# Moving the "plus one" values and their rounded high halves from the start of attention into the last wide sweep on the scalar engine, with a new place for `v_hi` in the attention layout

A Trainium2 kernel in raw Bass, reviewed for correctness before it was run.

## The reference

~~~python
import numpy as np
import jax
import jax.numpy as jnp
def _softmax(x, axis=-1):
    return jax.nn.softmax(x, axis=axis)
def _gelu(x):
    return jax.nn.gelu(x, approximate=True)
def _silu(x):
    return jax.nn.silu(x)
def _sigmoid(x):
    return jax.nn.sigmoid(x)
def _layernorm(x, axis=-1, eps=1e-05):
    m = jnp.mean(x, axis=axis, keepdims=True)
    v = jnp.var(x, axis=axis, keepdims=True)
    return (x - m) / jnp.sqrt(v + eps)
def _scatter_add(tgt, idx, src, axis=0):
    return tgt.at[idx].add(src)
def _segment_sum(src, seg, n):
    return jax.ops.segment_sum(src, seg, n)
kernel_name = 'mk_adj_resnorm_d4_adj_r2_9172c1'
def setup_inputs(seed: int=0):
    np.random.seed(seed)
    _w = jnp.asarray
    def _rec_inputs():
        import jax
        import jax.numpy as jnp
        _gk = jax.random.key(seed)
        x = -0.000929 + 1 * jax.random.normal(jax.random.fold_in(_gk, 1), (4096, 128), jnp.float32)
        _w = (1.0 + jnp.arange(4096, dtype=jnp.float32)) ** (-0.5)
        _w = _w / _w.mean()
        _pij = jnp.clip(0.00390625 * _w[:, None] * _w[None, :], 0.0, 1.0)
        _a = jax.random.uniform(jax.random.fold_in(_gk, 2), (4096, 4096)) < _pij
        _a = jnp.logical_or(_a, jnp.eye(4096, dtype=bool))
        _af = _a.astype(jnp.float32)
        _af = _af * jax.random.uniform(jax.random.fold_in(_gk, 3), (4096, 4096), jnp.float32, 0.05, 1)
        adj = _af
        return (x, adj)
    x, adj = _rec_inputs()
    def _L0_gnn_setup():
        import jax, jax.numpy as jnp
        import numpy as np
        N = 4096
        F_IN = 128
        F_OUT = 128
        key = jax.random.key(seed)
        k1, k2, k3, k4, k5 = jax.random.split(key, 5)
        x = jax.random.normal(k1, (N, F_IN), dtype=jnp.float32)
        adj = jax.random.uniform(k2, (N, N), dtype=jnp.float32)
        kernel = jax.random.normal(k3, (F_IN, F_OUT), dtype=jnp.float32) * 0.05
        bias = jax.random.normal(k4, (F_OUT,), dtype=jnp.float32) * 0.05
        beta = jax.random.uniform(k5, (N,), dtype=jnp.float32)
        return {'x': x, 'adj': adj, 'kernel': kernel, 'bias': bias, 'beta': beta}
    _L0_gnn_all = _L0_gnn_setup()
    _L0_gnn_in = {k: v for k, v in _L0_gnn_all.items() if k in ('kernel', 'bias', 'beta')}
    del _L0_gnn_all
    def _L1_gnn_setup():
        import jax, jax.numpy as jnp
        import numpy as np
        N, D_IN, F1, F2, D_OUT = (5000, 128, 20, 20, 128)
        def _gcn(h, adj, W, b):
            return adj @ (h @ W) + b
        key = jax.random.key(seed)
        ks = jax.random.split(key, 8)
        x = jax.random.normal(ks[0], (N, D_IN), dtype=jnp.float32)
        adj = jax.random.uniform(ks[1], (N, N), dtype=jnp.float32)
        def glorot(k, fi, fo):
            s = 1.0 / np.sqrt(fi)
            return jax.random.uniform(k, (fi, fo), dtype=jnp.float32, minval=-s, maxval=s)
        W1 = glorot(ks[2], D_IN, F1)
        b1 = jnp.zeros((F1,), jnp.float32)
        W2 = glorot(ks[3], F1, F2)
        b2 = jnp.zeros((F2,), jnp.float32)
        W3 = glorot(ks[4], F2, D_OUT)
        b3 = jnp.zeros((D_OUT,), jnp.float32)
        return {'x': x, 'adj': adj, 'W1': W1, 'b1': b1, 'W2': W2, 'b2': b2, 'W3': W3, 'b3': b3}
    _L1_gnn_all = _L1_gnn_setup()
    _L1_gnn_in = {k: v for k, v in _L1_gnn_all.items() if k in ('W1', 'b1', 'W2', 'b2', 'W3', 'b3')}
    del _L1_gnn_all
    def _L2_gnn_setup():
        import jax, jax.numpy as jnp
        import numpy as np
        OVERFLOW_MARGIN = 1e-08
        N, D, OUT = (4096, 128, 128)
        key = jax.random.key(seed)
        k1, k2, k3 = jax.random.split(key, 3)
        values = jax.random.normal(k1, (N, D), dtype=jnp.float32)
        adjacency = jax.random.uniform(k2, (N, N), dtype=jnp.float32)
        W = jax.random.normal(k3, (D, OUT), dtype=jnp.float32) * 0.05
        b = jnp.zeros((OUT,), dtype=jnp.float32)
        return {'values': values, 'adjacency': adjacency, 'W': W, 'b': b}
    _L2_gnn_all = _L2_gnn_setup()
    _L2_gnn_in = {k: v for k, v in _L2_gnn_all.items() if k in ('W', 'b')}
    del _L2_gnn_all
    def _L3_gnn_setup():
        import jax, jax.numpy as jnp
        import numpy as np
        N = 4096
        D = 128
        def _xavier(key, shape):
            fan_in, fan_out = shape
            limit = float(np.sqrt(6.0 / (fan_in + fan_out)))
            return jax.random.uniform(key, shape, jnp.float32, -limit, limit)
        key = jax.random.key(seed)
        kH, kA, k1, k2, k3, k4 = jax.random.split(key, 6)
        return {'H': jax.random.normal(kH, (N, D), jnp.float32), 'adj': jax.random.uniform(kA, (N, N), jnp.float32), 'W_l': _xavier(k1, (D, D)), 'W_r': _xavier(k2, (D, D)), 'W_h': _xavier(k3, (D, D)), 'W_g': _xavier(k4, (D, D)), 'gamma': jnp.zeros((1,), jnp.float32)}
    _L3_gnn_all = _L3_gnn_setup()
    _L3_gnn_in = {k: v for k, v in _L3_gnn_all.items() if k in ('W_l', 'W_r', 'W_h', 'W_g', 'gamma')}
    del _L3_gnn_all
    return {'x': x, 'adj': adj, 'L0_gnn_kernel': _L0_gnn_in['kernel'], 'L0_gnn_bias': _L0_gnn_in['bias'], 'L0_gnn_beta': _L0_gnn_in['beta'], 'L1_gnn_W1': _L1_gnn_in['W1'], 'L1_gnn_b1': _L1_gnn_in['b1'], 'L1_gnn_W2': _L1_gnn_in['W2'], 'L1_gnn_b2': _L1_gnn_in['b2'], 'L1_gnn_W3': _L1_gnn_in['W3'], 'L1_gnn_b3': _L1_gnn_in['b3'], 'L2_gnn_W': _L2_gnn_in['W'], 'L2_gnn_b': _L2_gnn_in['b'], 'L3_gnn_W_l': _L3_gnn_in['W_l'], 'L3_gnn_W_r': _L3_gnn_in['W_r'], 'L3_gnn_W_h': _L3_gnn_in['W_h'], 'L3_gnn_W_g': _L3_gnn_in['W_g'], 'L3_gnn_gamma': _L3_gnn_in['gamma']}
def reference(x, adj, L0_gnn_kernel, L0_gnn_bias, L0_gnn_beta, L1_gnn_W1, L1_gnn_b1, L1_gnn_W2, L1_gnn_b2, L1_gnn_W3, L1_gnn_b3, L2_gnn_W, L2_gnn_b, L3_gnn_W_l, L3_gnn_W_r, L3_gnn_W_h, L3_gnn_W_g, L3_gnn_gamma):
    import jax
    import jax.numpy as jnp
    def _L0_gnn_ref(x, adj, kernel, bias, beta):
        import jax, jax.numpy as jnp
        import numpy as np
        N = 4096
        F_IN = 128
        F_OUT = 128
        inv_deg = 1.0 / (jnp.sum(adj, axis=1) + beta)
        agg = adj @ x + beta[:, None] * x
        out = inv_deg[:, None] * agg @ kernel + bias
        return out
    def _L1_gnn_ref(x, adj, W1, b1, W2, b2, W3, b3):
        import jax, jax.numpy as jnp
        import numpy as np
        N, D_IN, F1, F2, D_OUT = (5000, 128, 20, 20, 128)
        def _gcn(h, adj, W, b):
            return adj @ (h @ W) + b
        h = jax.nn.relu(_gcn(x, adj, W1, b1))
        h = jax.nn.relu(_gcn(h, adj, W2, b2))
        h = jax.nn.relu(_gcn(h, adj, W3, b3))
        return jax.nn.relu(h + x)
    def _L2_gnn_ref(values, adjacency, W, b):
        import jax, jax.numpy as jnp
        import numpy as np
        OVERFLOW_MARGIN = 1e-08
        N, D, OUT = (4096, 128, 128)
        fc_sc = values @ W + b
        d = jnp.sum(adjacency, axis=1)
        d_inv_sqrt = 1.0 / (jnp.sqrt(d) + OVERFLOW_MARGIN)
        laplacian = adjacency * d_inv_sqrt[:, None] * d_inv_sqrt[None, :]
        return laplacian @ fc_sc
    def _L3_gnn_ref(H, adj, W_l, W_r, W_h, W_g, gamma):
        import jax, jax.numpy as jnp
        import numpy as np
        N = 4096
        D = 128
        def _xavier(key, shape):
            fan_in, fan_out = shape
            limit = float(np.sqrt(6.0 / (fan_in + fan_out)))
            return jax.random.uniform(key, shape, jnp.float32, -limit, limit)
        H_l = H @ W_l
        H_r = H @ W_r
        S = H_l @ H_r.T
        beta = jax.nn.softmax(S, axis=-1)
        B = beta @ H
        O = B @ W_h @ W_g
        return adj @ H + gamma * O
    x = _layernorm(x + _L0_gnn_ref(x, adj, L0_gnn_kernel, L0_gnn_bias, L0_gnn_beta), axis=-1)
    x = _layernorm(x + _L1_gnn_ref(x, adj, L1_gnn_W1, L1_gnn_b1, L1_gnn_W2, L1_gnn_b2, L1_gnn_W3, L1_gnn_b3), axis=-1)
    x = _layernorm(x + _L2_gnn_ref(x, adj, L2_gnn_W, L2_gnn_b), axis=-1)
    x = _layernorm(x + _L3_gnn_ref(x, adj, L3_gnn_W_l, L3_gnn_W_r, L3_gnn_W_h, L3_gnn_W_g, L3_gnn_gamma), axis=-1)
    return x
_drawn_inputs = setup_inputs
def setup_inputs(seed=0):
    import zlib
    import numpy as np
    out = dict(_drawn_inputs(seed))
    spreads = {'L1_gnn_b1': (0.0, 0.1),
     'L1_gnn_b2': (0.0, 0.8),
     'L1_gnn_b3': (0.0, 0.8),
     'L2_gnn_b': (0.0, 0.1)}
    factors = {'L0_gnn_beta': 8.0}
    for name, (base, spread) in spreads.items():
        noise = np.random.default_rng([zlib.crc32(name.encode()), seed]).standard_normal(out[name].shape)
        drawn = base * np.exp(spread * noise) if base else spread * noise
        out[name] = jnp.asarray(drawn.astype(out[name].dtype))
    for name, factor in factors.items():
        out[name] = (out[name] * factor).astype(out[name].dtype)
    return out
~~~

## The kernel before

This version passed the check below.

Parts that the change does not touch are left out, as marked.

~~~python
from contextlib import ExitStack
import numpy as np
from collections import namedtuple
import concourse.bass as bass
from concourse import mybir
F32 = mybir.dt.float32
F32R = mybir.dt.float32r
ALU = mybir.AluOpType
ACT = mybir.ActivationFunctionType
AX_X = mybir.AxisListType.X
P = 128
N = 4096
D = 128
H = 20
HA = H + 1
NB = N // P
CB = 4
CW = CB * P
NC = NB // CB
GB = 2
NG = NB // GB
TW = GB * CW
NSWEEP = 6
NARROW = (1, 2, 3)
FLAT = (0, 1, 2, 3)
S4, S5 = 4, 5
RAW = 8
HL = 4
XP = 4
EPS = 1e-5
SQRT_GUARD = 1e-8
GQ = N // CW
KP = NB // 2
PW = 2 * CW
NT = GQ * KP
SUB_AT = 18
EXP_AT = 19
LAG = 21
RING = 22
SPLIT = tuple(k for k in range(KP) if k % 4)
HALF = tuple(range(1, KP, 2))
SPLIT_PAIRS = [n for n in range(NT) if n % KP in (SPLIT if n // KP < GQ - 2 else HALF)]
NPH = 3
NSPLIT = len(SPLIT)
STAGES = {
# ... lines 46 to 55 left out
ORDER = (tuple(range(NC)), tuple(reversed(range(NC))), tuple(range(NC)), tuple(reversed(range(NC))))
AHEAD = (1, 2, 2)
LATE = (0, 1, 2, 3)
FILL = {4: (4, 5), 5: (5,)}
KEPT = tuple((c, c + 1) if c + 1 < NC else (c, c - 1) for c in range(NC))
# ... lines 61 to 103 left out
ITEMS, T_WIDE = plan()
PLAIN = [[n for n, i in enumerate(ITEMS[0, c]) if not i.fused] for c in range(NC)]
PLAIN_SPLIT = (0, 4, 5, 5, 5, 5, 4, 2)
# ... lines 107 to 110 left out
SPLIT_LIST = [(c, n) for c in range(NC) for n in SPLIT_0[c]]
# ... lines 112 to 122 left out
T_FIRST = sum(not i.kept for c in range(NC) for i in ITEMS[0, c])
# ... lines 124 to 127 left out
STORES = [(s, r) for s in FLAT for r in range(NC) if any(i.fused for i in ITEMS[s, r])]
# ... lines 129 to 134 left out
def build(nc, adj_s, x_dram, beta_in, ident_in, comb_in, w, out):
    with ExitStack() as ctx:
        def sb(name, shape, dt=F32, on=ctx):
            return on.enter_context(nc.sbuf_tensor(name, shape, dt))
        def bank(name):
            return ctx.enter_context(nc.psum_tensor(name, [P, CW], F32))
# ... lines 141 to 193 left out
            with ExitStack() as narrow:
                kept_e = sb("kept_e", [P, 4, TW], F32, narrow)
            with ExitStack() as early:
                x_hi = sb("x_hi", [P, NB * D], F32R, early)
            st5_hi = sb("st5_hi", [P, NB * D], F32R, swp)
            with ExitStack() as early:
                x_lo = sb("x_lo", [P, NB * D], F32R, early)
            with ExitStack() as narrow:
                kept_late = sb("kept_late", [P, 4, TW], F32, narrow)
            st5_lo = sb("st5_lo", [P, NB * D], F32R, swp)
            sums = sb("sums", [P, NC, CW], F32, swp)
            at = sb("at", [P, CW], F32, swp)
            xb = sb("xb", [P, CW], F32, swp)
            xt = sb("xt", [P, CW], F32, swp)
            xs = sb("xs", [P, CW], F32, swp)
            bx = sb("bx", [P, CW], F32, swp)
            rsum = sb("rsum", [P, TW], F32, swp)
        with ExitStack() as att:
            k_hi = sb("k_hi", [P, N - CW], F32R, att)
            k_lo = sb("k_lo", [P, N - CW], F32R, att)
            p_hi = sb("p_hi", [P, NPH, PW], F32R, att)
            v_hi = sb("v_hi", [P, NSPLIT, 2 * D], F32R, att)
            peak = sb("peak", [P, PW], F32, att)
            folded_peak = sb("folded_peak", [P, CW], F32, att)
            with ExitStack() as plain:
                ring = sb("ring", [P, RING, PW], F32, plain)
            ring_lo = sb("ring_lo", [P, RING, PW], F32R, att)
            bt = sb("bt", [P, CW], F32, att)
            q_hi = sb("q_hi", [P, 2, CW], F32R, att)
            q_lo = sb("q_lo", [P, 2, CW], F32R, att)
            k0_hi = sb("k0_hi", [P, CW], F32R, att)
            k0_lo = sb("k0_lo", [P, CW], F32R, att)
            m4, lrec, lg = (sb(n, [P, CB], F32, att) for n in ("m4", "lrec", "lg"))
            stats_a = sb("stats_a", [P, CB, 6], F32, att)
            ve_a, std_a, rstd_a, nmr_a = (sb(n, [P, NB], F32, att) for n in ("ve_a", "std_a", "rstd_a", "nmr_a"))
        h_b = rsum[:, 0:NB * H]
        row_folded = sums[:, 0, :]
        row_picker = comb[:, H:HA]
        w_t = bx
        w_qk, w_hg = k0, w_l2
        acc01 = ctx.enter_context(nc.psum_tensor("acc01", [P, PW], F32))
        acc = [acc01[:, 0:CW], acc01[:, CW:PW]]
        rs01 = ctx.enter_context(nc.psum_tensor("rs01", [P, PW], F32))
        e0, e1 = bank("e0"), bank("e1")
        e23 = ctx.enter_context(nc.psum_tensor("e23", [P, PW], F32))
        e2, e3 = e23[:, 0:CW], e23[:, CW:PW]
        ahead = [rs01[:, 0:CW], rs01[:, CW:PW]]
        free_banks = (e0, e1)
        def sem(name):
            return ctx.enter_context(nc.semaphore(name))
# ... lines 244 to 256 left out
        S = {k: sem(f"s_{k}") for k in STAGES}
        (wt_mm, wt_done, wt_mean, wt_scaled, wt_centred, qk_mm, qk_done, q_mm, q_hi_done,
# ... lines 259 to 261 left out
         fin_std, fin_rc, fin_nmr, fin_x, fin_xa, l_mm, wq_hi_done, wq_lo_done) = (sem(n) for n in (
# ... lines 263 to 266 left out
            "fin_std fin_rc fin_nmr fin_x fin_xa l_mm wq_hi_done wq_lo_done").split())
        def cols(t, c, width=CW):
            return t[:, c * width:(c + 1) * width] if isinstance(c, int) else t[:, bass.ds(c * width, width)]
        def blocks(ap, n=CB):
            return ap.rearrange("p (b f) -> p b f", b=n)
        def spread(ap, n=CB, width=D):
            return ap.unsqueeze(2).broadcast_to([P, n, width])
        def over_blocks(ap, n=CB):
            return ap.unsqueeze(1).broadcast_to([P, n, D])
        def chunks(eng, step):
            for s in range(NSWEEP):
# ... lines 278 to 283 left out
                with eng.Fori(0, (NC - 2) // 2) as i:
                    step(s, i * 2 + 2, 0)
                    step(s, i * 2 + 3, 1)
        def first(c):
            return isinstance(c, int) and c == 0
        def before(s, c):
# ... lines 290 to 368 left out
        TURNED = {r: [q for q in range(NC) if (q + 1 if q > 3 else q + 2) == r] for r in range(NC)}
        S4_PREPARED = {0: 2, 1: 1, 14: 0}
        LN_PARTS = ((0, NB - CB), (NB - CB, NB))
        ACT_FIRST, DVE_FIRST, ACT_SECOND = (0, 6), (6, 20), (20, NB - CB)
        DVE_LAST, ACT_LAST = (NB - CB, NB - 2), (NB - 2, NB)
        RESULT = (ACT_FIRST + ("fin_xa", 1), DVE_FIRST + ("fin_x", 1), ACT_SECOND + ("fin_xa", 2),
# ... lines 375 to 406 left out
        def _(sp):
# ... lines 408 to 439 left out
            first_of_1 = min(i.seq for r in range(NC) for i in ITEMS[1, r] if not i.kept)
            def step(s, c, par):
                if s in FLAT:
                    flat(s, c)
# ... lines 444 to 454 left out
        def _(pool):
            pool.wait_ge(first_in, 16 * len(consts_first))
            pool.wait_ge(x_in[0], 16)
            def keep_old_x(s, c):
                if s == 5:
                    if first(c):
                        pool.wait_ge(S[summed(4)], done(summed(4), 4, NC - 1))
                    else:
                        pool.wait_ge(S["xfin"], done("xfin", 5, c) - 1)
                        pool.wait_ge(S["mm1"], done("mm1", 5, c) - 1)
                    pool.wait_ge(S["norm"], done("norm", 4, NC - 1))
                else:
                    if not (s == 0 and first(c)):
                        pool.wait_ge(S[summed(s)], done(summed(s), s, c) - 1)
                    if s in (3, 4) and first(c):
                        pool.wait_ge(S["norm"], done("norm", {3: 0, 4: 3}[s], NC - 1))
                alone(pool)
                if s == 0 and first(c):
                    pool.wait_ge(const_in, n_const)
                if s == 0:
                    nc.gpsimd.tensor_tensor(blocks(xb[:, :]), blocks(cols(x, c)), over_blocks(bias0[:, :]),
                                            ALU.add).then_inc(S["xb"], 1)
                else:
                    nc.gpsimd.tensor_copy(xb[:, :], cols(x, row(s, c))).then_inc(S["xb"], 1)
            def first_row(c):
                for n in range(NG):
                    if n == 1 and c > 0:
                        if c == 1:
                            for part in range(1, XP):
                                pool.wait_ge(x_in[part], 16)
                        keep_old_x(0, c - 1)
                    if n == 5:
                        if c > 0:
                            pool.wait_ge(pe_acc, c)
                            alone(pool)
                        nc.gpsimd.tensor_tensor(blocks(bx[:, :]), blocks(cols(x, c)), spread(cols(beta, c, CB)),
                                                ALU.mult).then_inc(S["bx"], 1)
            def step(s, c, par):
                if s == 0:
                    first_row(c)
                    return
                ps, pc = before(s, c)
                if ps in STAGES["xb"]:
                    keep_old_x(ps, pc)
            chunks(pool, step)
            keep_old_x(5, NC - 1)
            def add_one(j):
                part = cols(x, j, 2 * CW)
                nc.gpsimd.tensor_tensor(blocks(part, NC), blocks(part, NC),
                                        ones_f[:, :].unsqueeze(1).broadcast_to([P, NC, D]),
                                        ALU.add).then_inc(v1_done, 1)
            def values_lo(j):
                k = SPLIT[j]
                pool.wait_ge(vh_done, j + 1)
                if k % 2 == 0:
                    pool.wait_ge(q_mm, 1)
                    pool.wait_ge(k_lo_done, 2)
                nc.gpsimd.tensor_tensor(value_lo(k), x[:, 2 * k * D:2 * (k + 1) * D],
                                        v_hi[:, j, :].bitcast(F32), ALU.subtract).then_inc(vl_done, 1)
            def weights_lo(n):
                m = split_no(n)
                pool.wait_ge(ph_done, m + 1)
                nc.gpsimd.tensor_tensor(ring_lo[:, n % RING, :], slot(n), p_hi[:, m % NPH, :].bitcast(F32),
                                        ALU.subtract).then_inc(pl_done, 1)
            pool.wait_ge(pe_tile, tile_no(S5, NC - 1, NG - 1) + 1)
            pool.wait_ge(S["xb"], done("xb", 5, NC - 1))
            for j in range(NC // 2):
                add_one(j)
            for j in range(min(NSPLIT, 9)):
                values_lo(j)
            for n in range(NT):
                if 9 <= n + 7 < NSPLIT:
                    values_lo(n + 7)
                if n in SPLIT_PAIRS:
                    weights_lo(n)
        @block.scalar
        def _(act):
            def stationary_hi(d):
                act.wait_ge(S["vw"], done("vw", 3, ORDER[3].index(d)))
                nc.scalar.activation(cols(st_hi, d), cols(v, d), ACT.Copy).then_inc(st_hi_done, 1)
            def stationary5_hi(d):
                act.wait_ge(S["norm"], done("norm", 4, d))
                nc.scalar.activation(cols(st5_hi, d), cols(x, d), ACT.Copy).then_inc(st5_hi_done, 1)
            def evacuate(s, c, par):
                if s in NARROW:
                    return
                if s == 0:
                    act.wait_ge(pe_acc, c + 1)
                else:
                    act.wait_ge(pe_tile, tile_no(s, c, NG - 1) + 1)
                if not (s == 0 and first(c)):
                    act.wait_ge(S["mm1"], done("mm1", s, c) - 1)
                nc.scalar.activation(at[:, :], acc[par][:, :], ACT.Copy).then_inc(S["at"], 1)
            def store_ahead(s, r):
                if (s, r) not in STORES:
                    return
                wait_row(act, s, r)
                if s > 0:
                    act.wait_ge(S["at"], done("at", s, r))
                nc.scalar.activation(sums[:, row(s, r), :], ahead[r % 2], ACT.Copy).then_inc(sums_done, 1)
            def second(s, c):
                if s == 0:
                    act.wait_ge(S["mm1"], done("mm1", s, c))
                    nc.scalar.activation(sq[:, :], e1[:, 0:CB], ACT.Sqrt).then_inc(S["sq"], 1)
                elif s in (1, 2):
                    act.wait_ge(S["mm1"], done("mm1", s, c))
                    nc.scalar.activation(xt[0:H, :], e2[0:H, :], ACT.Relu,
                                         bias=(b1 if s == 1 else b2)[:, 0:1]).then_inc(S["h1"], 1)
                elif s == 5:
                    act.wait_ge(S["mm1"], done("mm1", s, c))
                    nc.scalar.activation(cols(v, c), e2[:, :], ACT.Copy).then_inc(S["ht"], 1)
            def deviation(s, c):
                if s in STAGES["std"]:
# ... lines 568 to 577 left out
            def transposed(s, c):
                if s in STAGES["xt"]:
                    act.wait_ge(S["tx"], done("tx", s, c))
                    if not (s == 0 and first(c)):
                        act.wait_ge(S["mu"], done("mu", s, c) - 1)
                    nc.scalar.activation(xt[:, :], e2[:, :], ACT.Copy).then_inc(S["xt"], 1)
            def next_h(s, c):
                if s in STAGES["uw"]:
# ... lines 586 to 589 left out
                    nc.scalar.activation(h_blocks(s + 1, row(s, c)), blocks(e3[:, 0:CB * H]),
                                         ACT.Copy).then_inc(S["uw"], 1)
            def operand_hi(part):
                act.wait_ge(x_in[part], 16)
                nc.scalar.activation(cols(x_hi, part, NB * D // XP), cols(x, part, NB * D // XP),
                                     ACT.Copy).then_inc(x_hi_done, 1)
            def first_row(c):
                for n, i in enumerate(ITEMS[0, c]):
                    if c == 0 and n % (NG // XP) == 0:
                        operand_hi(n * XP // NG)
                    if n in SPLIT_0[c]:
                        u = split_no_0(c, n)
                        wait_tile(act, 0, c, i)
                        if u >= HL:
                            act.wait_ge(pe_tile, SPLIT_AT[SPLIT_LIST[u - HL]])
                        nc.scalar.activation(t0_hi[:, u % HL, :], tile_of(0, c, i), ACT.Copy).then_inc(hi_done, 1)
                    if c == 0:
                        if n == 4:
# ... lines 608 to 647 left out
            def step(s, c, par):
# ... lines 649 to 652 left out
                    flat(s, c)
                    return
                ps, pc = before(s, c)
                for g in range(NG):
                    if s == S4 and first(c) and g in S4_PREPARED:
                        stationary_hi(S4_PREPARED[g])
                    if s == S4 and g == 3 and not (isinstance(c, int) and c < 2):
                        stationary5_hi(c - 2)
                    if s == S5 and first(c) and g in (3, 13):
                        stationary5_hi(NC - 2 if g == 3 else NC - 1)
                    k = slot_no(s, c, g)
                    act.wait_ge(raw_in[k], landed(s, c, g))
                    if not (s == S4 and first(c) and g < HL):
                        act.wait_ge(pe_tile, tile_no(s, c, g) - (HL - 1))
                    nc.scalar.activation(t_hi[:, g % HL, :], raw[:, k, :], ACT.Copy).then_inc(hi_done, 1)
                    if g == 2:
                        evacuate(ps, pc, 1 - par)
                    if g == 4:
                        second(ps, pc)
                    if s == 5 and g == 6 and not (isinstance(c, int) and c < 2):
                        keys_hi(pc)
                    if g == 8:
                        deviation(ps, pc)
                    if g == 10:
                        normalise(ps, pc)
                    if g == 12:
                        transposed(ps, pc)
                if s == 5 and first(c):
                    act.wait_ge(wt_mm, 1)
                    nc.scalar.activation(w_t[:, 0:3 * D], e1[:, 0:3 * D], ACT.Copy).then_inc(wt_done, 1)
                if s == 5 and isinstance(c, int) and c == 1:
                    act.wait_ge(qk_mm, 1)
                    nc.scalar.activation(wq_hi[:, :], e1[:, 0:D], ACT.Copy).then_inc(wq_hi_done, 1)
                    nc.scalar.activation(w_qk[:, :], e1[:, 0:D], ACT.Copy)
                    nc.scalar.activation(w_hg[:, :], e1[:, D:2 * D], ACT.Copy).then_inc(qk_done, 1)
                    nc.scalar.activation(k0_hi[:, :], cols(v, 0), ACT.Copy).then_inc(k_hi_done, 1)
                    query_hi(0)
            def keys_hi(c):
                act.wait_ge(S["ht"], done("ht", 5, c))
                nc.scalar.activation(cols(k_hi, c - 1), cols(v, c), ACT.Copy).then_inc(k_hi_done, 1)
            def query_hi(i):
                act.wait_ge(q_mm, i + 1)
                nc.scalar.activation(q_hi[:, i % 2, :], query_bank(i)[:, :], ACT.Copy).then_inc(q_hi_done, 1)
            for dst, src in consts_first:
                nc.scalar.dma_start(dst[:, :], src).then_inc(first_in, 16)
            chunks(act, step)
            evacuate(5, NC - 1, 1)
            def values_hi(j):
                k = SPLIT[j]
                act.wait_ge(v1_done, 2 * k * D // (2 * CW) + 1)
                nc.scalar.activation(v_hi[:, j, :], x[:, 2 * k * D:2 * (k + 1) * D], ACT.Copy).then_inc(vh_done, 1)
            def exponent(n):
                act.wait_ge(subbed, n + 1)
                nc.scalar.activation(slot(n), slot(n), ACT.Exp).then_inc(exped, 1)
                if n in SPLIT_PAIRS:
                    m = split_no(n)
                    act.wait_ge(exped, n + 1)
                    if m >= NPH:
                        act.wait_ge(pv_mm, SPLIT_PAIRS[m - NPH] + 1)
                    nc.scalar.activation(p_hi[:, m % NPH, :], slot(n), ACT.Copy).then_inc(ph_done, 1)
            def copy_scores(t):
                act.wait_ge(s_mm, t + 1)
                if t >= RING:
                    act.wait_ge(pv_mm, t - RING + 1)
                nc.scalar.activation(slot(t), score_bank(t)[:, :], ACT.Copy).then_inc(s_copied, 1)
            def evacuate_weighted(i):
                act.wait_ge(pv_mm, (i + 1) * KP)
                if i > 0:
                    act.wait_ge(out_mm, i)
                nc.scalar.activation(bt[:, :], acc[i % 2][:, :], ACT.Copy).then_inc(bt_done, 1)
            def last_deviation(part):
                a, b = LN_PARTS[part]
                act.wait_ge(fin_ve, part + 1)
                nc.scalar.activation(std_a[:, a:b], ve_a[:, a:b], ACT.Sqrt).then_inc(fin_std, 1)
            def last_norm(part, a, b):
                act.wait_ge(fin_nmr, part + 1)
                for n in range(a, b):
                    i = nc.scalar.activation(block_of(xf, n), block_of(xf, n), ACT.Identity,
                                             bias=nmr_a[:, n:n + 1], scale=rstd_a[:, n:n + 1])
                i.then_inc(fin_xa, 1)
            def tick(t):
                i, after = ends(t)
                if 0 <= t - EXP_AT < NT:
                    exponent(t - EXP_AT)
                if t < NT:
                    copy_scores(t)
                if t == 0:
                    second(5, NC - 1)
                if t == 2:
                    keys_hi(NC - 1)
                if i is not None and after == 1:
                    evacuate_weighted(i)
                if t < NT - KP and t % KP == KP - 6:
                    query_hi(t // KP + 1)
                if 11 <= t < 11 + NSPLIT:
                    values_hi(t - 11)
            ticks(tick)
            last_deviation(0)
            last_norm(0, *ACT_FIRST)
            evacuate_weighted(GQ - 1)
            last_norm(0, *ACT_SECOND)
            last_deviation(1)
            last_norm(1, *ACT_LAST)
        @block.vector
        def _(dve):
            nc.vector.memset(ones_d[:, :], 1.0 / D).then_inc(memset_done, 1)
            nc.vector.memset(ones_f[:, :], 1.0).then_inc(memset_done, 1)
            nc.vector.memset(rs01[:, :], 0.0).then_inc(memset_done, 1)
            nc.vector.memset(h_a[:, :], 1.0).then_inc(memset_done, 1)
            def row_sum(c, k):
                m, n = PLAIN[c][0], PLAIN[c][k]
                mine, other = ITEMS[0, c][m], ITEMS[0, c][n]
                wait_tile(dve, 0, c, other)
                if k == 1:
                    wait_tile(dve, 0, c, mine)
                    if c > 0:
                        dve.wait_ge(S["rr"], done("rr", 0, c) - 1)
                    nc.vector.tensor_tensor(rsum[:, :], tile_of(0, c, mine), tile_of(0, c, other),
                                            ALU.add).then_inc(sum_done, 1)
                    return
                dve.wait_ge(sum_done, sums_through(c, n) - 1)
                nc.vector.tensor_tensor(rsum[:, :], rsum[:, :], tile_of(0, c, other), ALU.add).then_inc(sum_done, 1)
            def fold(c):
                dve.wait_ge(sum_done, sums_through(c, PLAIN[c][-1]))
                if c > 0:
                    dve.wait_ge(S["mm1"], done("mm1", 0, c) - 1)
                nc.vector.tensor_tensor(row_folded, rsum[:, 0:CW], rsum[:, CW:2 * CW],
                                        ALU.add).then_inc(S["rr"], 1)
            def operand_lo(part):
                dve.wait_ge(x_hi_done, part + 1)
                nc.vector.tensor_tensor(cols(x_lo, part, NB * D // XP), cols(x, part, NB * D // XP),
                                        cols(x_hi, part, NB * D // XP).bitcast(F32), ALU.subtract).then_inc(x_lo_done, 1)
            def remainder(c, n):
                u = split_no_0(c, n)
                dve.wait_ge(hi_done, u + 1)
                nc.vector.tensor_tensor(t_lo[:, u % HL, :], tile_of(0, c, ITEMS[0, c][n]),
                                        t0_hi[:, u % HL, :].bitcast(F32), ALU.subtract).then_inc(lo_done, 1)
            def first_row(c):
                for n in range(NG):
# ... lines 792 to 808 left out
            def stationary_lo(d):
                dve.wait_ge(st_hi_done, ORDER[3].index(d) + 1)
                nc.vector.tensor_tensor(cols(st_lo, d), cols(v, d), cols(st_hi, d).bitcast(F32),
                                        ALU.subtract).then_inc(st_lo_done, 1)
            def stationary5_lo(d):
                dve.wait_ge(st5_hi_done, d + 1)
                nc.vector.tensor_tensor(cols(st5_lo, d), cols(x, d), cols(st5_hi, d).bitcast(F32),
                                        ALU.subtract).then_inc(st5_lo_done, 1)
            def evacuate_narrow(s, r):
                if s not in NARROW:
# ... lines 819 to 822 left out
                if stored(s - 1, c) or s == 1 and c in FILL:
                    if s == 1 and c in FILL:
                        dve.wait_ge(fill_done, len(FILL))
                    else:
                        dve.wait_ge(sums_done, stored(s - 1, c))
                    nc.vector.tensor_tensor(at[:, :], acc[r % 2], sums[:, c, :], ALU.add).then_inc(S["at"], 1)
                else:
                    nc.vector.tensor_copy(at[:, :], acc[r % 2]).then_inc(S["at"], 1)
            def degrees(s, c):
                if first(c):
                    dve.wait_ge(const_in, n_const)
                dve.wait_ge(S["sq"], done("sq", s, c))
                nc.vector.tensor_tensor(deg[:, :], e1[:, 0:CB], cols(beta, c, CB), ALU.add).then_inc(S["deg"], 1)
                nc.vector.tensor_scalar(dg2[:, :], sq[:, :], SQRT_GUARD, None, ALU.add).then_inc(S["dg2"], 1)
                dve.wait_ge(S["deg"], done("deg", s, c))
                nc.vector.reciprocal(inv[:, :], deg[:, :]).then_inc(S["inv"], 1)
                dve.wait_ge(S["dg2"], done("dg2", s, c))
                nc.vector.reciprocal(cols(dinv, c, CB), dg2[:, :]).then_inc(S["dinv0"], 1)
            def residual_1(s, c):
                if s in STAGES["t1"]:
# ... lines 843 to 850 left out
                    elif s == 3:
                        nc.vector.tensor_tensor(blocks(xs[:, :]), blocks(e0[:, :]), over_blocks(bias3[:, :]),
                                                ALU.add).then_inc(S["b3"], 1)
                        dve.wait_ge(S["b3"], done("b3", s, c))
                        dve.wait_ge(S["xb"], done("xb", s, c))
                        nc.vector.scalar_tensor_tensor(out=xs[:, :], in0=xs[:, :], scalar=0.0, in1=xb[:, :],
                                                       op0=ALU.max, op1=ALU.add).then_inc(S["t1"], 1)
                    else:
                        dve.wait_ge(S["xb"], done("xb", s, c))
                        scale = cols(dinv, c, CB)
                        for b in range(CB):
# ... lines 862 to 865 left out
            def residual_2(s, c):
                if s in STAGES["resid"]:
                    dve.wait_ge(S["t1"], done("t1", s, c))
                    if s == 3:
                        nc.vector.scalar_tensor_tensor(out=xs[:, :], in0=xs[:, :], scalar=0.0, in1=xb[:, :],
                                                       op0=ALU.max, op1=ALU.add).then_inc(S["resid"], 1)
                    else:
                        dve.wait_ge(S["xb"], done("xb", s, c))
                        nc.vector.tensor_tensor(xs[:, :], xs[:, :], xb[:, :], ALU.add).then_inc(S["resid"], 1)
                elif s == 5:
                    dve.wait_ge(S["mm1"], done("mm1", s, c))
                    dve.wait_ge(S["xb"], done("xb", s, c))
                    nc.vector.tensor_tensor(cols(xf, c), e0[:, :], xb[:, :], ALU.add).then_inc(S["xfin"], 1)
            def statistics(s, c):
                if s in STAGES["bst"]:
# ... lines 881 to 889 left out
                    dve.wait_ge(S["agg"], done("agg", s, c))
                    nc.vector.tensor_scalar(ve[:, :], mv[:, :, 1], EPS, None, ALU.add).then_inc(S["var"], 1)
            def scales(s, c):
                if s in STAGES["rc"]:
# ... lines 894 to 898 left out
            def laplacian_h(r):
                dve.wait_ge(S["mu"], done("mu", 3, r))
                c = row(3, r)
                here = blocks(cols(v, c))
                nc.vector.tensor_tensor(here, blocks(e3[:, :]), over_blocks(bias_l2[:, :]), ALU.add).then_inc(S["lb"], 1)
                dve.wait_ge(S["lb"], done("lb", 3, r))
                nc.vector.tensor_tensor(here, here, spread(cols(dinv, c, CB)), ALU.mult).then_inc(S["vw"], 1)
            def flat(s, r):
                ps, pr = before(s, r)
                if ps == 0:
# ... lines 909 to 912 left out
                    for n, c in enumerate(sorted(FILL)):
                        dve.wait_ge(fill_mm, n + 1)
                        dve.wait_ge(sums_done, stored(0, c))
                        nc.vector.tensor_tensor(sums[:, c, :], (ahead[0], acc[0])[n], sums[:, c, :],
                                                ALU.add).then_inc(fill_done, 1)
                    return
                evacuate_narrow(ps, pr)
                if ps == 3:
# ... lines 921 to 926 left out
                    if r > 2:
                        stationary_lo(row(3, r - 3))
            def step(s, c, par):
                if s == 0:
                    first_row(c)
# ... lines 932 to 937 left out
                for g in range(NG):
# ... lines 939 to 944 left out
                    nc.vector.tensor_tensor(t_lo[:, k, :], raw[:, slot_no(s, c, g), :],
                                            t_hi[:, k, :].bitcast(F32), ALU.subtract).then_inc(lo_done, 1)
                    if g == 3 and s == S4 and first(c):
                        evacuate_narrow(ps, pc)
# ... lines 949 to 1089 left out
        def _(pe):
# ... lines 1091 to 1237 left out
            def fill(n):
# ... lines 1239 to 1242 left out
                else:
                    pe.wait_ge(S["at"], done("at", 1, 0) - 2)
                for d in FILL[c]:
                    wait_h(pe, 0, d)
# ... lines 1247 to 1251 left out
            def opening(s):
# ... lines 1253 to 1255 left out
                if s == 1:
                    epilogue_1(ps, pr, pr % 2)
                    fill(0)
                    fill(1)
                    pe.wait_ge(S["at"], done("at", 1, 1) - 2)
                    for n in parts[1]:
                        products(s, 1, n)
# ... lines 1263 to 1265 left out
                else:
                    pe.wait_ge(S["at"], done("at", s, 0) - 2)
                    for n in parts[0]:
                        products(s, 0, n)
# ... lines 1270 to 1303 left out
            def narrow_sweep(s, r):
# ... lines 1305 to 1310 left out
                begin = 1 if r == 2 else 0
                pe.wait_ge(S["at"], done("at", s, r) - 2)
                for n in range(len(items)):
                    products(s, r, n)
# ... lines 1315 to 1320 left out
                    if s == 3:
                        for q in TURNED[r]:
                            if n == (2 + begin if q < r - 1 else 9):
                                epilogue_3(3, q)
                            if n == (4 + begin if q < r - 1 else 12):
                                epilogue_4(3, q)
            def step(s, c, par):
                if s == 0:
                    first_sweep(c, par)
                elif s in FLAT:
                    narrow_sweep(s, c)
                else:
                    wide_sweep(s, c, par)
            def wide_sweep(s, c, par):
                ps, pc = before(s, c)
                a = acc[par]
                st_h, st_l = (st_hi, st_lo) if s == S4 else (st5_hi, st5_lo)
                late = 1 if s == S4 and first(c) else 0
                pe.wait_ge(S["at"], done("at", s, c) - 2)
                for g in range(NG):
                    k, gg = g % HL, group_no(s, c, g)
# ... lines 1342 to 1372 left out
            def scores(t):
# ... lines 1374 to 1380 left out
                if t == 2:
                    pe.wait_ge(S["at"], done("at", 5, NC - 1))
                if same_bank_earlier(t) is not None:
                    pe.wait_ge(s_copied, same_bank_earlier(t) + 1)
# ... lines 1385 to 1387 left out
                    o = score_bank(t)[:, u * CW:(u + 1) * CW]
                    kh, kl = key_block(2 * k + u)
                    mm(o, kh, qh, start=True, stop=False)
                    mm(o, kh, ql, start=False, stop=False)
                    n = mm(o, kl, qh, start=False, stop=True)
                n.then_inc(s_mm, 1)
            def transpose_peak(i):
                pe.wait_ge(folded, i + 1)
                for b in range(CB):
                    n = mm(block_of(free_banks[i % 2], b), block_of(folded_peak, b), ident[:, :],
                           is_transpose=True, start=True, stop=True)
                n.then_inc(mt_mm, 1)
            def peak_row(i):
                pe.wait_ge(m4_done, i + 1)
                for b in range(CB):
                    n = mm(block_of(free_banks[i % 2], b), m4[:, b:b + 1].broadcast_to([P, P]), ident[:, :],
                           is_transpose=True, start=True, stop=True)
                n.then_inc(row_mm, 1)
            def weighted(n):
                i, k = divmod(n, KP)
                pe.wait_ge(exped, n + 1)
                if i == 0 and k % 4 == 0:
                    pe.wait_ge(v1_done, k // 4 + 1)
                if k == 0 and i > 1:
                    pe.wait_ge(lrec_done, i - 1)
                o = acc[i % 2][:, :]
                if n in SPLIT_PAIRS:
                    j, m = SPLIT.index(k), split_no(n)
                    if i == 0:
                        pe.wait_ge(vl_done, j + 1)
                    pe.wait_ge(ph_done, m + 1)
                    for u in range(2):
                        vh, ph = block_of(v_hi[:, j, :], u), p_hi[:, m % NPH, u * CW:(u + 1) * CW]
                        mm(o, vh, ph, start=(k == 0 and u == 0), stop=False)
                        mm(o, block_of(value_lo(k), u), ph, start=False, stop=False)
                    pe.wait_ge(pl_done, m + 1)
                    for u in range(2):
                        r = mm(o, block_of(v_hi[:, j, :], u), ring_lo[:, n % RING, u * CW:(u + 1) * CW],
                               start=False, stop=(k == KP - 1 and u == 1))
                    r.then_inc(pv_mm, 1)
                    return
                for u in range(2):
                    b = 2 * k + u
                    r = mm(o, block_of(x, b), slot(n)[:, u * CW:(u + 1) * CW], start=(b == 0), stop=(b == NB - 1))
                r.then_inc(pv_mm, 1)
            def out_proj(i):
                pe.wait_ge(bt_done, i + 1)
                for b in range(CB):
                    n = mm(acc[i % 2][:, b:b + 1], block_of(bt, b), ones_d[:, 0:1], start=True, stop=True)
                n.then_inc(l_mm, 1)
                for b in range(CB):
                    n = mm(block_of(free_banks[i % 2], b), block_of(bt, b), w_hg[:, :], start=True, stop=True)
                n.then_inc(out_mm, 1)
            def tick(t):
                i, after = ends(t)
                if t < NT:
                    scores(t)
                if t == 0:
                    epilogue_1(5, NC - 1, 1)
# ... lines 1447 to 1458 left out
INPUTS = ["beta", "L0_gnn_kernel", "L0_gnn_bias", "L1_gnn_W1", "L1_gnn_b1", "L1_gnn_W2", "L1_gnn_b2", "L1_gnn_b3",
          "L2_gnn_W", "L2_gnn_b", "L3_gnn_W_l", "L3_gnn_W_r", "L3_gnn_W_h", "L3_gnn_W_g",
          "L3_gnn_gamma"]
def kernel(**inputs):
# ... lines 1463 to 1479 left out
    aps = {k: nc.dram_tensor(f"in_{k}", a.shape, F32, kind="ExternalInput").ap() for k, a in arrays.items()}
    out = nc.dram_tensor("out", (P, NB * D), F32, kind="ExternalOutput").ap()
# ... lines 1482 to 1485 left out
~~~

## The change

The attention stage needs the values x + 1, plus a float32r high half of the pairs that run as split products. The earlier version added the one on GpSimd after the last sweep and rounded the pairs on the scalar engine at ticks 11 to 22. This version does both on the scalar engine during sweep 5, one chunk per row, with an `Identity` activation whose bias is one, so only chunk 7 is left for ticks 3 and 4. `v_hi` becomes flat and moves behind the ring, over sweep storage that is idle by then, and GpSimd only computes the low halves.

~~~diff
--- before.py
+++ after.py
@@ -211,14 +211,14 @@
         with ExitStack() as att:
             k_hi = sb("k_hi", [P, N - CW], F32R, att)
             k_lo = sb("k_lo", [P, N - CW], F32R, att)
             p_hi = sb("p_hi", [P, NPH, PW], F32R, att)
-            v_hi = sb("v_hi", [P, NSPLIT, 2 * D], F32R, att)
-            peak = sb("peak", [P, PW], F32, att)
-            folded_peak = sb("folded_peak", [P, CW], F32, att)
             with ExitStack() as plain:
                 ring = sb("ring", [P, RING, PW], F32, plain)
             ring_lo = sb("ring_lo", [P, RING, PW], F32R, att)
+            v_hi = sb("v_hi", [P, NSPLIT * 2 * D], F32R, att)
+            peak = sb("peak", [P, PW], F32, att)
+            folded_peak = sb("folded_peak", [P, CW], F32, att)
             bt = sb("bt", [P, CW], F32, att)
             q_hi = sb("q_hi", [P, 2, CW], F32R, att)
             q_lo = sb("q_lo", [P, 2, CW], F32R, att)
             k0_hi = sb("k0_hi", [P, CW], F32R, att)
@@ -497,35 +497,27 @@
                 if ps in STAGES["xb"]:
                     keep_old_x(ps, pc)
             chunks(pool, step)
             keep_old_x(5, NC - 1)
-            def add_one(j):
-                part = cols(x, j, 2 * CW)
-                nc.gpsimd.tensor_tensor(blocks(part, NC), blocks(part, NC),
-                                        ones_f[:, :].unsqueeze(1).broadcast_to([P, NC, D]),
-                                        ALU.add).then_inc(v1_done, 1)
             def values_lo(j):
                 k = SPLIT[j]
-                pool.wait_ge(vh_done, j + 1)
+                pool.wait_ge(vh_done, k // 2 + 1)
+                pool.wait_ge(v1_done, k // 2 + 1)
                 if k % 2 == 0:
                     pool.wait_ge(q_mm, 1)
                     pool.wait_ge(k_lo_done, 2)
                 nc.gpsimd.tensor_tensor(value_lo(k), x[:, 2 * k * D:2 * (k + 1) * D],
-                                        v_hi[:, j, :].bitcast(F32), ALU.subtract).then_inc(vl_done, 1)
+                                        cols(v_hi, j, 2 * D).bitcast(F32), ALU.subtract).then_inc(vl_done, 1)
             def weights_lo(n):
                 m = split_no(n)
                 pool.wait_ge(ph_done, m + 1)
                 nc.gpsimd.tensor_tensor(ring_lo[:, n % RING, :], slot(n), p_hi[:, m % NPH, :].bitcast(F32),
                                         ALU.subtract).then_inc(pl_done, 1)
             pool.wait_ge(pe_tile, tile_no(S5, NC - 1, NG - 1) + 1)
             pool.wait_ge(S["xb"], done("xb", 5, NC - 1))
-            for j in range(NC // 2):
-                add_one(j)
-            for j in range(min(NSPLIT, 9)):
+            for j in range(NSPLIT):
                 values_lo(j)
             for n in range(NT):
-                if 9 <= n + 7 < NSPLIT:
-                    values_lo(n + 7)
                 if n in SPLIT_PAIRS:
                     weights_lo(n)
         @block.scalar
         def _(act):
@@ -670,8 +662,12 @@
                     if g == 4:
                         second(ps, pc)
                     if s == 5 and g == 6 and not (isinstance(c, int) and c < 2):
                         keys_hi(pc)
+                    if s == 5 and g == 9 and not first(c):
+                        values_hi(pc, 1 - par)
+                    if s == 5 and g == 10 and not first(c):
+                        values_one(pc)
                     if g == 8:
                         deviation(ps, pc)
                     if g == 10:
                         normalise(ps, pc)
@@ -686,8 +682,20 @@
                     nc.scalar.activation(w_qk[:, :], e1[:, 0:D], ACT.Copy)
                     nc.scalar.activation(w_hg[:, :], e1[:, D:2 * D], ACT.Copy).then_inc(qk_done, 1)
                     nc.scalar.activation(k0_hi[:, :], cols(v, 0), ACT.Copy).then_inc(k_hi_done, 1)
                     query_hi(0)
+            def values_hi(c, odd):
+                act.wait_ge(S["xb"], done("xb", 5, c))
+                at, width = (c * (3 * D) - D, 4 * D) if odd else (c * (3 * D), 2 * D)
+                start = c * CW if odd else c * CW + 2 * D
+                if isinstance(c, int):
+                    hi, plain = v_hi[:, at:at + width], x[:, start:start + width]
+                else:
+                    hi, plain = v_hi[:, bass.ds(at, width)], x[:, bass.ds(start, width)]
+                nc.scalar.activation(hi, plain, ACT.Identity, bias=ones_f[:, 0:1]).then_inc(vh_done, 1)
+            def values_one(c):
+                act.wait_ge(vh_done, c + 1)
+                nc.scalar.activation(cols(x, c), cols(x, c), ACT.Identity, bias=ones_f[:, 0:1]).then_inc(v1_done, 1)
             def keys_hi(c):
                 act.wait_ge(S["ht"], done("ht", 5, c))
                 nc.scalar.activation(cols(k_hi, c - 1), cols(v, c), ACT.Copy).then_inc(k_hi_done, 1)
             def query_hi(i):
@@ -696,12 +704,8 @@
             for dst, src in consts_first:
                 nc.scalar.dma_start(dst[:, :], src).then_inc(first_in, 16)
             chunks(act, step)
             evacuate(5, NC - 1, 1)
-            def values_hi(j):
-                k = SPLIT[j]
-                act.wait_ge(v1_done, 2 * k * D // (2 * CW) + 1)
-                nc.scalar.activation(v_hi[:, j, :], x[:, 2 * k * D:2 * (k + 1) * D], ACT.Copy).then_inc(vh_done, 1)
             def exponent(n):
                 act.wait_ge(subbed, n + 1)
                 nc.scalar.activation(slot(n), slot(n), ACT.Exp).then_inc(exped, 1)
                 if n in SPLIT_PAIRS:
@@ -743,10 +747,12 @@
                 if i is not None and after == 1:
                     evacuate_weighted(i)
                 if t < NT - KP and t % KP == KP - 6:
                     query_hi(t // KP + 1)
-                if 11 <= t < 11 + NSPLIT:
-                    values_hi(t - 11)
+                if t == 3:
+                    values_hi(NC - 1, 1)
+                if t == 4:
+                    values_one(NC - 1)
             ticks(tick)
             last_deviation(0)
             last_norm(0, *ACT_FIRST)
             evacuate_weighted(GQ - 1)
@@ -1405,10 +1411,10 @@
                 n.then_inc(row_mm, 1)
             def weighted(n):
                 i, k = divmod(n, KP)
                 pe.wait_ge(exped, n + 1)
-                if i == 0 and k % 4 == 0:
-                    pe.wait_ge(v1_done, k // 4 + 1)
+                if i == 0 and k % 2 == 0:
+                    pe.wait_ge(v1_done, k // 2 + 1)
                 if k == 0 and i > 1:
                     pe.wait_ge(lrec_done, i - 1)
                 o = acc[i % 2][:, :]
                 if n in SPLIT_PAIRS:
@@ -1416,14 +1422,14 @@
                     if i == 0:
                         pe.wait_ge(vl_done, j + 1)
                     pe.wait_ge(ph_done, m + 1)
                     for u in range(2):
-                        vh, ph = block_of(v_hi[:, j, :], u), p_hi[:, m % NPH, u * CW:(u + 1) * CW]
+                        vh, ph = block_of(v_hi, 2 * j + u), p_hi[:, m % NPH, u * CW:(u + 1) * CW]
                         mm(o, vh, ph, start=(k == 0 and u == 0), stop=False)
                         mm(o, block_of(value_lo(k), u), ph, start=False, stop=False)
                     pe.wait_ge(pl_done, m + 1)
                     for u in range(2):
-                        r = mm(o, block_of(v_hi[:, j, :], u), ring_lo[:, n % RING, u * CW:(u + 1) * CW],
+                        r = mm(o, block_of(v_hi, 2 * j + u), ring_lo[:, n % RING, u * CW:(u + 1) * CW],
                                start=False, stop=(k == KP - 1 and u == 1))
                     r.then_inc(pv_mm, 1)
                     return
                 for u in range(2):
~~~

## The check

The check is the build for the chip, then a run in the instruction-level simulator with its race detector on. The run must end, and the outputs must be finite and agree with the reference within bounds. The ways it can end:

A. it passes
B. a data race: two accesses to the same memory (SBUF, PSUM or DRAM) that nothing orders, a PSUM bank conflict among them
C. a semaphore race: a wait that different increments can meet, or an increment or clear that is not ordered with a wait and can change what the wait sees
D. deadlock or hang: instructions wait on each other for ever, whether the build finds the cycle, the simulator stops, or the run times out
E. NaN or inf turns up in an output or on the way
F. wrong values: finite, but they differ from the reference by more than the check allows
G. a read of memory that was never written or still holds another tile's data, or an access out of bounds
H. the build refuses the kernel: no space, an operand or instruction that the hardware rules do not allow, or a check of the builder such as low-precision accumulation
I. the chip stops the program with an error

## The review, before the run

**Overlay of `v_hi` (highest risk).** It is an `att` tensor, yet it is now written while `swp` buffers are live.
- The new `att` offsets are `k_hi` 0–14 KiB, `k_lo` 14–28, `p_hi` 28–40, ring 40–128, `v_hi` 128–140, `peak` 140–144, `folded_peak` 144–146 and `bt` 146–148. From `bt` on, nothing moves.
- The head of `swp` is not shown. Two stationary halves, `raw`, `t_hi` and `t_lo` make 32+32+16+16 = 96 KiB. That puts `st5_hi` at 96, `st5_lo` at 112, `sums` at 128–144, `at` at 144 and `xb` at 146–148.
- The old version supports this. It wrote `q_hi` (148–152) during sweep 5 without touching live `xb`, and `k_hi`/`k_lo` over storage that was already dead.
- `v_hi` therefore lies on `sums`. Its last visible reader is `evacuate_narrow` for sweep 3. That read feeds `S["at"]` and PE, long before row 1 of sweep 5.

**Ring, `peak`, `folded_peak`.** Ring slots now cover `raw` from 40 KiB through `st5_lo`. `copy_scores` waits `s_mm`, which PE raises after its last sweep tile. `folded_peak` covers `at`. PE reads `at` in `epilogue_1(5, NC - 1, 1)` at tick 0, and a fold needs sixteen ticks of scores. Safe.

**In-place write of x by `values_one(c)`.**
- Pool's copy into `xb` is ordered by `act.wait_ge(S["xb"], done("xb", 5, c))`.
- Any earlier PE transpose of x is ordered by the `mm1` wait in `second(5, pc)` at g 4, ahead of g 9 and 10. For chunk 7 that is tick 0 against ticks 3 and 4.
- `stationary5_lo` on DVE is ordered through PE. Row 0 of sweep 5 consumes every `st5_lo` chunk, and ACT waits `pe_tile` from row 0 before row 1 g 9.
- `values_hi` reads before `values_one` writes, by `act.wait_ge(vh_done, c + 1)`.
- Sweep 5's stationary operand is `st5_hi`/`st5_lo`, so changing x does not disturb it. The residual uses `xb`, copied before the addition.

**Counts.** `vh_done` and `v1_done` each rise once per chunk: 0 in row 1, 1 to 6 in the dynamic loop, 7 in the ticks. That makes 8, with ACT as the only visible producer. Pool needs `k // 2 + 1`, at most 8. PE waits at even k for 1 to 8, which covers k+1 too.

**Indices.** An even chunk c = 2m holds split pair 4m+1, j = 3m, column 6mD = 3cD, width 2D, source at `c * CW + 2 * D`. An odd chunk c = 2m+1 holds pairs 4m+2 and 4m+3, j = 3m+1, column 3cD − D, width 4D. The last write ends at 20D + 4D = 24D, the width of `v_hi`. `1 - par` is the parity of `pc`. `block_of(v_hi, 2 * j + u)` matches. The local name `at` shadows the tensor only inside `values_hi`.

**Deadlock.** `xb(5,pc)` needs only `xfin` and `mm1` of the row before, plus `norm` of sweep 4. Pool's last two `values_lo` wait for ACT ticks 3 and 4, which need early scores only. `weights_lo` starts after tick 19. No cycle.

**Numerics and build.** An activation computes func(scale·in + bias) in fp32, as the Trainium skill states in "ScalarE: Activation LUTs", so the sum matches the old add. The remainder is taken from the stored x + 1. `ones_f` is set at the start and was already read at the end before. Total space is unchanged. Two-sided dynamic slices on ACT already exist in `keys_hi`.

**Least trust: the target of `value_lo`, which is not shown.** The old `vh_done` wait came at tick 11 or later and ordered Pool after much of PE and DVE. Now only the last `pe_tile`, `xb`, the two counts and, for even k, `q_mm` ≥ 1 and `k_lo_done` ≥ 2 remain. Odd pairs are always split, so they can live in x itself, and both new waits cover that. Even pairs are read plain in the last two query chunks and need other storage. Their explicit waits were redundant under the old timing, which suggests they were written for an early start.

Chances: A 82%, B 8%, C 1%, D 2%, E 1%, F 3%, G 1%, H 2%, I 0%.
Forecast: A

## The result

The version passed the check.

## An earlier try

An earlier version of this change failed with a data race:

~~~text
RaceCondition: Single-core race (core 0)
WRITE(x) without proper synchronization with prior op READ(x) which is Activation instruction #501, but this WRITE is only synchronized with Activation instructions through #496.
Prior Instruction I-2982 : ACT Activation wait:S[s_xb]>=25 out=[dt.float32r@v_hi_set:[[3072, 128], [1, 256]]] in=[dt.float32@x_set+256:[[4096, 128], [1, 256]], dt.float32@ones_f_set:[[128, 128], [1, 1]], 1, 0] func=ActivationFunctionType.Identity  update:S[vh_done]++1
Current Instruction I-2983 : ACT Activation out=[dt.float32@x_set:[[4096, 128], [1, 512]]] in=[dt.float32@x_set:[[4096, 128], [1, 512]], dt.float32@ones_f_set:[[128, 128], [1, 1]], 1, 0] func=ActivationFunctionType.Identity  update:S[v1_done]++1
~~~

From that version to this one:

~~~diff
--- before.py
+++ after.py
@@ -659,18 +659,20 @@
                     nc.scalar.activation(t_hi[:, g % HL, :], raw[:, k, :], ACT.Copy).then_inc(hi_done, 1)
                     if g == 2:
                         evacuate(ps, pc, 1 - par)
                     if g == 4:
                         second(ps, pc)
                     if s == 5 and g == 6 and not (isinstance(c, int) and c < 2):
                         keys_hi(pc)
                     if s == 5 and g == 9 and not first(c):
                         values_hi(pc, 1 - par)
+                    if s == 5 and g == 10 and not first(c):
+                        values_one(pc)
                     if g == 8:
                         deviation(ps, pc)
                     if g == 10:
                         normalise(ps, pc)
                     if g == 12:
                         transposed(ps, pc)
                 if s == 5 and first(c):
                     act.wait_ge(wt_mm, 1)
                     nc.scalar.activation(w_t[:, 0:3 * D], e1[:, 0:3 * D], ACT.Copy).then_inc(wt_done, 1)
@@ -684,18 +686,20 @@
             def values_hi(c, odd):
                 act.wait_ge(S["xb"], done("xb", 5, c))
                 at, width = (c * (3 * D) - D, 4 * D) if odd else (c * (3 * D), 2 * D)
                 start = c * CW if odd else c * CW + 2 * D
                 if isinstance(c, int):
                     hi, plain = v_hi[:, at:at + width], x[:, start:start + width]
                 else:
                     hi, plain = v_hi[:, bass.ds(at, width)], x[:, bass.ds(start, width)]
                 nc.scalar.activation(hi, plain, ACT.Identity, bias=ones_f[:, 0:1]).then_inc(vh_done, 1)
+            def values_one(c):
+                act.wait_ge(vh_done, c + 1)
                 nc.scalar.activation(cols(x, c), cols(x, c), ACT.Identity, bias=ones_f[:, 0:1]).then_inc(v1_done, 1)
             def keys_hi(c):
                 act.wait_ge(S["ht"], done("ht", 5, c))
                 nc.scalar.activation(cols(k_hi, c - 1), cols(v, c), ACT.Copy).then_inc(k_hi_done, 1)
             def query_hi(i):
                 act.wait_ge(q_mm, i + 1)
                 nc.scalar.activation(q_hi[:, i % 2, :], query_bank(i)[:, :], ACT.Copy).then_inc(q_hi_done, 1)
             for dst, src in consts_first:
                 nc.scalar.dma_start(dst[:, :], src).then_inc(first_in, 16)
@@ -740,18 +744,20 @@
                     second(5, NC - 1)
                 if t == 2:
                     keys_hi(NC - 1)
                 if i is not None and after == 1:
                     evacuate_weighted(i)
                 if t < NT - KP and t % KP == KP - 6:
                     query_hi(t // KP + 1)
                 if t == 3:
                     values_hi(NC - 1, 1)
+                if t == 4:
+                    values_one(NC - 1)
             ticks(tick)
             last_deviation(0)
             last_norm(0, *ACT_FIRST)
             evacuate_weighted(GQ - 1)
             last_norm(0, *ACT_SECOND)
             last_deviation(1)
             last_norm(1, *ACT_LAST)
         @block.vector
         def _(dve):
~~~

## Which parts matter

Each of these was run through the same check:

- the change without its part at lines 501 to 513 (from `def add_one(j):`) of the kernel before: was refused by the build ("IndexError: too many indices for AP: access pattern is 2-dimensional, but 3 were indexed /   line 1492, in kernel: build(nc, aps["adj_s"], aps["x"], aps["beta"], aps["ident"], aps["comb"], aps, out) /   line 454, in build: @block.gpsimd")

## Why

**Same-engine order on `x`.** This is the one ordering on which a failed run bears. The earlier try wrote `cols(x, c)` straight after `values_hi` had read it, both on ACT, and the race detector refused it. The prior instruction reads `x_set+256` with 256 columns into `v_hi` at offset 0. Only c = 0 gives that: `c * CW + 2 * D` is 256, the width is `2 * D`, and `c * (3 * D)` is 0. The write that follows covers columns 0 to 511. The read was Activation #501, and the write was synchronized only through #496, so program order on one engine did not count.

The version that passed splits off `values_one`, which opens with `act.wait_ge(vh_done, c + 1)`. `values_hi` raises `vh_done` once per chunk, in chunk order, so c + 1 means that chunk c has been read. The call also moved to g == 10, and to `t == 4` for the last chunk. The wait is what names the read; the later place alone was not run.

**Other readers of `x`.** Pool's copy into `xb` must see the old value. `values_hi` waits `S["xb"]` for chunk c, and `values_one` comes after it on ACT. `stationary5_hi` also reads `x` on ACT, and `stationary5_lo` reads it on DVE. The latter waits `st5_hi_done`, sweep 5's first row on PE uses both halves of every chunk, and ACT waits `pe_tile` before its next row reaches g == 10. The sweep itself then runs on `st5_hi` and `st5_lo`, so adding one to `x` leaves its products alone.

**Pool now waits for `v1_done` too.** Before, `values_hi` waited `v1_done`, so `vh_done` implied that the one was already in `x`. Now the high half is made first and `x` is changed second. `pool.wait_ge(vh_done, k // 2 + 1)` alone would let Pool subtract from an `x` that still lacks the one. The added `pool.wait_ge(v1_done, k // 2 + 1)` closes that. Leaving it out was not run.

**Counts.** Both semaphores reach 8: chunk 0 in row 1, chunks 1 to 6 in the dynamic loop, chunk 7 in the ticks. A pair is 2D columns and a chunk is 4D, so pair k lies in chunk `k // 2`. PE's wait at even k therefore covers k and k + 1. The old divisor, `k // 4 + 1`, counted increments of two chunks; kept here, it would have waited for too few chunks, 2 instead of 3 at k = 4 (not run).

**Columns of `v_hi`.** An even chunk 2m holds split pair j = 3m, written at 3cD with width 2D. An odd chunk holds j = 3m + 1 and 3m + 2, written at 3cD − D with width 4D. Readers use `cols(v_hi, j, 2 * D)` and `block_of(v_hi, 2 * j + u)`, which agree. The run without the part at `def add_one(j):` kept `v_hi[:, j, :]` and was refused with "too many indices for AP". It shows that this reader must use the flat shape, and nothing about ordering.

**Place of `v_hi`.** The writes now begin during sweep 5, so the bytes must be dead by then. By the sizes shown, the attention tensors before `v_hi` take 128 KiB: 14 + 14 + 12 + 88. If the sweep's head is 96 KiB, that is where `sums` starts, and its last visible read is for sweep 3. If `raw` also follows the two stationary halves in that head, the old place, 28 to 40 KiB for `p_hi` and 40 KiB for `v_hi`, would put `v_hi` on the raw tiles, which sweep 5 still fills (not run).

The evidence does not settle the exact sweep layout or where `value_lo` points, since those lines are left out. The pass says only that neither gave a race or a wrong result.

## On a chip

The simulator pass leaves open whether the chip rounds ACT's float32r output the same way and whether `Identity` with a bias gives the same last bit; the Trainium skill's page "ScalarE: Activation LUTs" gives identity a budget of 1 ULP, and nothing shown covers float32r rounding. Whether the read-then-write on ACT that the detector refused would go wrong on silicon is not shown either.

## The review in hindsight

The forecast was right. The step that decided it is "`values_hi` reads before `values_one` writes, by `act.wait_ge(vh_done, c + 1)`": the earlier try shows that this wait was missing there and that the detector refused the pair with neither the wait nor the later place. The counts and the columns of `v_hi` were also worked out correctly.

One small gap, and one doubt that came to nothing. The in-place write was closed for `stationary5_lo` by name but not for `stationary5_hi`, which reads `x` on ACT itself and so is the same kind of pair as the one that failed. The chain through `st5_hi_done`, PE and `pe_tile` covers it, but the review did not say so. The least trust went to the target of `value_lo`, on which no failed run shown bears; the same-engine order on `x` had the only recorded race. The byte offsets of the sweep buffers rest on left-out lines, which the review stated.

## What to carry to other kernels

When a step is changed to update a tensor in place, list every earlier reader, including those on the same engine: the run above refused a write straight after a read on one engine; the version that passed put a wait on the read's own semaphore between them and also moved the write later. When two producers swap order, recheck each consumer that waited only for the later one, since that wait may no longer imply the other. When a tensor changes shape, its writers and readers must change together; a reader left on the old shape was refused by the build.
